# A change to a kernel

A Trainium2 kernel in Tile for eight cores. Each change is traced through the code before it is run; then its result is given, and at the end why.

## The inputs

From the reference program:

~~~python
kernel_name = 'mk_prb_d1_jaxref_r4_a9d5df'
~~~

The reference program's inputs, by name, type and shape, before any split over the cores:

~~~text
L0_attn_x: bfloat16 [8, 512, 256]
L0_attn_ln1_g: bfloat16 [256]
L0_attn_ln1_b: bfloat16 [256]
L0_attn_ln2_g: bfloat16 [256]
L0_attn_ln2_b: bfloat16 [256]
L0_attn_att_time_mix: bfloat16 [1, 1, 256]
L0_attn_att_combined_mix: bfloat16 [1, 1, 256]
L0_attn_time_decay: bfloat16 [256]
L0_attn_time_first: bfloat16 [256]
L0_attn_Wk: bfloat16 [256, 256]
L0_attn_Wv: bfloat16 [256, 256]
L0_attn_Wr: bfloat16 [256, 256]
L0_attn_Wo: bfloat16 [256, 256]
L0_attn_ffn_time_mix: bfloat16 [1, 1, 256]
L0_attn_ffn_combined_mix: bfloat16 [1, 1, 256]
L0_attn_Fk: bfloat16 [1024, 256]
L0_attn_Fv: bfloat16 [256, 1024]
L0_attn_Fr: bfloat16 [256, 256]
L0_ffn_norm_weight: bfloat16 [256]
L0_ffn_router_weight: bfloat16 [16, 256]
L0_ffn_router_bias: bfloat16 [16]
L0_ffn_fc1_weight: bfloat16 [16, 1024, 256]
L0_ffn_fc1_bias: bfloat16 [16, 1024]
L0_ffn_fc2_weight: bfloat16 [16, 256, 1024]
L0_ffn_fc2_bias: bfloat16 [16, 256]
~~~

## The kernel

This version passes the check below. Parts that the changes do not touch are left out, as marked.

~~~python
import numpy as np
import concourse.bass as bass
from concourse import mybir
BF = mybir.dt.bfloat16
F32 = mybir.dt.float32
I32 = mybir.dt.int32
U32 = mybir.dt.uint32
A = mybir.AluOpType
AF = mybir.ActivationFunctionType
AX = mybir.AxisListType
RG = [list(range(8))]
EPS = 1e-5
ROUNDS = 6
MESH = ("core_a", "core_b", "hbm")
def input_shard_spec():
    return {
# ... lines 17 to 19 left out
        "L0_ffn_fc2_weight": (MESH, None, None),
        "L0_ffn_fc2_bias": (MESH, None),
    }
def kernel(tc, ins, outs):
# ... lines 24 to 30 stand in the diff
            return pp.tile([128, 1024], BF, name="tp")
        def ps_sm():
            return pp.tile([128, 512], F32, name="sm")
        def ps_tk():
            return pp.tile([128, 512], F32, name="tk")
        def ps_mm():
            return pp.tile([128, 512], F32, name="mm")
# ... lines 38 to 50 stand in the diff
        NV = len(vnames)
        vrow = cp.tile([NV, 256], BF, name="vrow")
# ... lines 53 to 66 stand in the diff
        for e in range(2):
# ... lines 68 to 155 stand in the diff
            V.bn_stats(st[:, i, :], x[:, i, :])
        for i in range(4):
            V.bn_aggr(mv[:, i, :], st[:, i, :])
        vv = wp.tile([128, 4], F32, name="vv")
        V.tensor_scalar(out=vv[:], in0=mv[:, :, 1], scalar1=1.0 + EPS, scalar2=EPS * EPS, op0=A.mult, op1=A.add)
        s = wp.tile([128, 4], F32, name="s")
        G.tensor_tensor(out=s[:], in0=vv[:], in1=mhalf[:], op=A.pow)
        wp16 = wp.tile([16, 256], F32, name="wp16")
        V.tensor_tensor(out=wp16[:], in0=rw[:], in1=nw16[:], op=A.mult)
        sq = wp.tile([16, 256], F32, name="sq")
        ss = wp.tile([16, 1], F32, name="ss")
        S_.activation(sq[:], wp16[:], AF.Square, accum_out=ss[:])
# ... lines 168 to 174 stand in the diff
            T.transpose(wtp[:, k * 16:(k + 1) * 16], wp16[:, k * 128:(k + 1) * 128], idf[0:16, 0:16])
        whl = wp.tile([128, 2, 2, 16], BF, name="whl")
        wtv = wtp[:, 0:32].rearrange("p (k e) -> p k e", k=2)
        V.tensor_copy(whl[:, :, 0, :], wtv)
        V.tensor_tensor(out=whl[:, :, 1, :], in0=wtv, in1=whl[:, :, 0, :], op=A.subtract)
# ... lines 180 to 195 left out
        L = wp.tile([128, 4, 16], F32, name="L")
        mW = wp.tile([128, 4, 16], F32, name="mW")
        def b4(ap):
            return ap.unsqueeze(2).broadcast_to([128, 4, 16])
        def b16(ap):
            return ap.unsqueeze(1).broadcast_to([128, 4, 16])
# ... lines 202 to 208 stand in the diff
        V.tensor_copy(lt[:, 0:512], ltp[0:16, :])
        lr = wp.tile([16, 514], F32, name="lr")
        with tc.collective(replica_groups=RG, shared_outs=[lr[:]], sems=1) as cc:
            (rv,) = cc.sems
            inc = cc.remote_dma_broadcast_einops(lr[:], lt[:], remote_sem=rv, rearrange="R (S e) f -> S (R e) f")
# ... lines 214 to 284 stand in the diff
        inc_t = wp.tile([128, 64], F32, name="inc_t")
        V.tensor_tensor_scan(out=inc_t[:], data0=d0[:], data1=wpp[:, 64:128], initial=0.0, op0=A.mult, op1=A.add)
        exc = wp.tile([128, 2, 8, 4], F32, name="exc")
        exf = exc[:].rearrange("p e r i -> p (e r i)")
        V.tensor_tensor(out=exf, in0=inc_t[:], in1=wpp[:, 64:128], op=A.subtract)
        pos = wp.tile([128, 64], F32, name="pos")
# ... lines 291 to 362 stand in the diff
        T.transpose(vtp[:, 32:48], b1row[:], idb[0:16, 0:16])
        vc = cp.tile([128, 48], F32, name="vc")
        for k in range(2):
            V.tensor_copy(vc[:, k * 16:k * 16 + NV], vtp[:, k * 16:k * 16 + NV])
        V.tensor_copy(vc[:, 32:48], vtp[:, 32:48])
        def vec(n, k):
            return vc[:, k * 16 + n:k * 16 + n + 1]
        c1 = cp.tile([128, 2, 2], F32, name="c1")
        for blk, (tmi, cmi) in enumerate([(2, 3), (8, 9)]):
# ... lines 372 to 380 left out
        def transpose_w(name, nat, nb, nk, scale=None, eng=None):
            o = wp.tile([128, nk, nb * 128], BF, name=name)
            blocks = [(k, b) for k in range(nk) for b in range(nb)]
            for c0 in range(0, len(blocks), 8):
                tp = ps_tp()
                part = blocks[c0:c0 + 8]
                for n, (k, b) in enumerate(part):
                    T.transpose(tp[:, n * 128:(n + 1) * 128], nat[:, b, k * 128:(k + 1) * 128], idb[:])
                of = o[:].rearrange("p k c -> p (k c)")[:, c0 * 128:(c0 + len(part)) * 128]
                src = tp[:, 0:len(part) * 128]
                if scale is None:
                    if eng == "v":
                        V.tensor_copy(of, src)
                    else:
                        S_.copy(of, src)
                elif isinstance(scale, float):
                    S_.activation(of, src, AF.Copy, scale=scale)
                else:
# ... lines 399 to 431 stand in the diff
        V.memset(Ai[:, :, 0:1], 0.0)
        V.memset(Bi[:, :, 0:1], 0.0)
# ... lines 434 to 441 stand in the diff
            vp = ps_mm()
            for k in range(2):
                T.matmul(vp[:], wvT[:, k, m * 128:(m + 1) * 128], xm[:, k, :], start=k == 0, stop=k == 1)
            V.tensor_tensor(out=kv[:, m, :], in0=vp[:], in1=kk[:, m, :], op=A.mult)
            rpz = ps_mm()
            for k in range(2):
                T.matmul(rpz[:], wrT[:, k, m * 128:(m + 1) * 128], xm[:, k, :], start=k == 0, stop=k == 1)
            S_.activation(th[:, m, :], rpz[:], AF.Tanh, scale=0.5)
            V.tensor_tensor_scan(out=Bi[:, m, 1:513], data0=ed[:, m:m + 1].broadcast_to([128, 512]), data1=kk[:, m, :],
                                 initial=0.0, op0=A.mult, op1=A.add)
# ... lines 452 to 464 stand in the diff
        mv2 = wp.tile([128, 4, 2], F32, name="mv2")
# ... lines 466 to 468 left out
        for h in range(2):
            op = ps_mm()
            for i2 in range(2):
                i = 2 * h + i2
                reg = op[:, i2 * 256:(i2 + 1) * 256]
# ... lines 474 to 480 stand in the diff
            hs = slice(2 * h, 2 * h + 2)
            V.tensor_scalar(out=vv2[:, hs], in0=mv2[:, hs, 1], scalar1=EPS, scalar2=None, op0=A.add)
            G.tensor_tensor(out=s2[:, hs], in0=vv2[:, hs], in1=mhalf[:, hs], op=A.pow)
            V.scalar_tensor_tensor(out=ns2[:, hs], in0=mv2[:, hs, 0], scalar=-1.0, in1=s2[:, hs], op0=A.mult, op1=A.mult)
# ... lines 485 to 490 stand in the diff
                T.transpose(ztp2[:, k * 512 + i * 128:k * 512 + (i + 1) * 128], z2[:, i, k * 128:(k + 1) * 128], idb[:])
        X3 = wp.tile([128, 2, 514], BF, name="X3")
        V.memset(X3[:, :, 0:1], 0.0)
# ... lines 494 to 501 stand in the diff
            for k in range(2):
                T.matmul(fp[:], fkT[:, k, f * 128:(f + 1) * 128], xm2[:, k, :], start=k == 0, stop=k == 1)
# ... lines 504 to 511 stand in the diff
            rp2 = ps_mm()
            for i2 in range(2):
                i = 2 * h + i2
                for k in range(2):
                    T.matmul(rp2[:, i2 * 256:(i2 + 1) * 256], xm2[:, k, i * 128:(i + 1) * 128], frT[:, k, :], start=k == 0, stop=k == 1)
            S_.activation(th2[:, 2 * h:2 * h + 2, :].rearrange("p a f -> p (a f)"), rp2[:], AF.Tanh, scale=0.5)
            vp2 = ps_mm()
            for i2 in range(2):
                i = 2 * h + i2
                for f in range(8):
                    T.matmul(vp2[:, i2 * 256:(i2 + 1) * 256], k2[:, f, i * 128:(i + 1) * 128], fvT[:, f, :], start=f == 0, stop=f == 7)
# ... lines 523 to 592 stand in the diff
            for i2 in range(2):
                i = 2 * h + i2
                reg = ap_[:, i2 * 256:(i2 + 1) * 256]
                for n in range(8):
                    T.matmul(reg, ST[:, i, n, :], yr[:, n % 4, n // 4, :], start=n == 0, stop=False)
# ... lines 598 to 604 left out
        with tc.collective(replica_groups=RG, shared_outs=[fa[:]], sems=1) as cc:
            (rv,) = cc.sems
            inc = cc.remote_dma_broadcast_einops(fa[:], fin[:], remote_sem=rv, repeat="R p i f -> S p R i f")
            cc.wait_inc(rv, inc, acquire=[fa[:]])
        for r in range(8):
            eng = [SY, S_][r % 2]
            eng.dma_start(out=out[r].rearrange("(i p) f -> p i f", p=128), in_=fa[:, r])
~~~

## The check

Each version is built for the chip and then run in the instruction-level simulator with its race detector on. The run must end, and the outputs must be finite and agree with the reference within bounds. A version can fail by a data race, a semaphore race, a deadlock, NaN or inf, wrong values, a read of memory that it has not written, or a refusal by the build. The simulator fills memory that was never written with NaN and refuses most reads of bytes that still belong to an earlier tile. Tile gives a tile its slot at its first write; tiles of one tag take their slots in the order in which the code first writes them, while other ready work may be reordered; a deadlock over slots is found when the kernel is built.

## Change 1, to the kernel above

~~~diff
--- before.py
+++ after.py
@@ -24,7 +24,6 @@
     nc = tc.nc
     out = outs[0]
     V, S_, G, T, SY = nc.vector, nc.scalar, nc.gpsimd, nc.tensor, nc.sync
-    zall = nc.dram_tensor("zall", [4096, 256], BF)
     with tc.sbuf_pool(name="cst", bufs=1) as cp, tc.sbuf_pool(name="wk", bufs=1) as wp, \
             tc.sbuf_pool(name="rot", bufs=2) as rp, tc.psum_pool(name="ps", bufs=2) as pp:
         def ps_tp():
@@ -38,13 +37,16 @@
         x = wp.tile([128, 4, 256], BF, name="x")
         SY.dma_start(out=x[:], in_=ins["L0_attn_x"][0].rearrange("(i p) f -> p i f", p=128))
         rw = cp.tile([16, 256], BF, name="rw")
-        SY.dma_start(out=rw[:], in_=ins["L0_ffn_router_weight"][:, :])
+        S_.dma_start(out=rw[:], in_=ins["L0_ffn_router_weight"][:, :])
         nw16 = cp.tile([16, 256], BF, name="nw16")
-        SY.dma_start(out=nw16[:], in_=ins["L0_ffn_norm_weight"][:].unsqueeze(0).broadcast_to([16, 256]))
-        rb = cp.tile([128, 16], BF, name="rb")
-        SY.dma_start(out=rb[:], in_=ins["L0_ffn_router_bias"][:].unsqueeze(0).broadcast_to([128, 16]))
-        rbc = cp.tile([16, 1], BF, name="rbc")
-        SY.dma_start(out=rbc[:], in_=ins["L0_ffn_router_bias"][:].unsqueeze(1))
+        S_.dma_start(out=nw16[:], in_=ins["L0_ffn_norm_weight"][:].unsqueeze(0).broadcast_to([16, 256]))
+        def load_w(name, nb, cols, src):
+            t = wp.tile([128, nb, cols], BF, name=name)
+            SY.dma_start(out=t[:], in_=src.rearrange("(b p) f -> p b f", p=128))
+            return t
+        wk_n = load_w("wk_n", 2, 256, ins["L0_attn_Wk"][:, :])
+        wv_n = load_w("wv_n", 2, 256, ins["L0_attn_Wv"][:, :])
+        wr_n = load_w("wr_n", 2, 256, ins["L0_attn_Wr"][:, :])
         vnames = ["L0_attn_ln1_g", "L0_attn_ln1_b", "L0_attn_att_time_mix", "L0_attn_att_combined_mix",
                   "L0_attn_time_decay", "L0_attn_time_first", "L0_attn_ln2_g", "L0_attn_ln2_b",
                   "L0_attn_ffn_time_mix", "L0_attn_ffn_combined_mix", "L0_ffn_norm_weight"]
@@ -53,14 +55,7 @@
         for n, nm in enumerate(vnames):
             a = ins[nm]
             a = a[0] if len(a.shape) == 3 else a[:].unsqueeze(0)
-            SY.dma_start(out=vrow[n:n + 1, :], in_=a)
-        def load_w(name, nb, cols, src):
-            t = wp.tile([128, nb, cols], BF, name=name)
-            SY.dma_start(out=t[:], in_=src.rearrange("(b p) f -> p b f", p=128))
-            return t
-        wk_n = load_w("wk_n", 2, 256, ins["L0_attn_Wk"][:, :])
-        wv_n = load_w("wv_n", 2, 256, ins["L0_attn_Wv"][:, :])
-        wr_n = load_w("wr_n", 2, 256, ins["L0_attn_Wr"][:, :])
+            [S_, SY][n % 2].dma_start(out=vrow[n:n + 1, :], in_=a)
         wnat = wp.tile([128, 4, 2048], BF, name="wnat", tag="big16")
         f1_n = [wnat[:, e].rearrange("p (b f) -> p b f", b=8) for e in range(2)]
         f2_n = [wnat[:, 2 + e].rearrange("p (b f) -> p b f", b=2) for e in range(2)]
@@ -68,88 +63,29 @@
             SY.dma_start(out=f1_n[e], in_=ins["L0_ffn_fc1_weight"][e].rearrange("(b p) f -> p b f", p=128))
         b1row = cp.tile([16, 128], BF, name="b1row")
         SY.dma_start(out=b1row[:], in_=ins["L0_ffn_fc1_bias"][:, :].rearrange("e (b p) -> (e b) p", p=128))
-        b2row = [cp.tile([1, 256], BF, name=f"b2row{e}") for e in range(2)]
         for e in range(2):
-            SY.dma_start(out=b2row[e][:], in_=ins["L0_ffn_fc2_bias"][e:e + 1, :])
+            SY.dma_start(out=f2_n[e], in_=ins["L0_ffn_fc2_weight"][e].rearrange("(b p) f -> p b f", p=128))
         wo_n = load_w("wo_n", 2, 256, ins["L0_attn_Wo"][:, :])
         fk_n = load_w("fk_n", 8, 256, ins["L0_attn_Fk"][:, :])
         fr_n = load_w("fr_n", 2, 256, ins["L0_attn_Fr"][:, :])
-        for e in range(2):
-            SY.dma_start(out=f2_n[e], in_=ins["L0_ffn_fc2_weight"][e].rearrange("(b p) f -> p b f", p=128))
         fv_n = load_w("fv_n", 2, 1024, ins["L0_attn_Fv"][:, :])
+        b2row = cp.tile([1, 2, 256], BF, name="b2row")
+        SY.dma_start(out=b2row[:], in_=ins["L0_ffn_fc2_bias"][:, :].unsqueeze(0))
+        rb = cp.tile([128, 16], BF, name="rb")
+        SY.dma_start(out=rb[:], in_=ins["L0_ffn_router_bias"][:].unsqueeze(0).broadcast_to([128, 16]))
         idf = cp.tile([128, 128], F32, name="idf")
-        G.memset(idf[:], 1.0)
+        V.memset(idf[:], 1.0)
         G.affine_select(idf[:], idf[:], pattern=[[-1, 128]], compare_op=A.is_equal, fill=0.0, base=0, channel_multiplier=1)
         idb = cp.tile([128, 128], BF, name="idb")
         V.tensor_copy(idb[:], idf[:])
+        mhalf = cp.tile([128, 4], F32, name="mhalf")
+        V.memset(mhalf[:], -0.5)
+        phalf = cp.tile([16, 1], F32, name="phalf")
+        V.memset(phalf[:], 0.5)
         onesb = cp.tile([128, 128], BF, name="onesb")
         V.memset(onesb[:], 1.0)
         onesf = cp.tile([128, 128], F32, name="onesf")
         V.memset(onesf[:], 1.0)
-        mhalf = cp.tile([128, 4], F32, name="mhalf")
-        V.memset(mhalf[:], -0.5)
-        phalf = cp.tile([16, 1], F32, name="phalf")
-        V.memset(phalf[:], 0.5)
-        tri = cp.tile([128, 128], BF, name="tri")
-        G.affine_select(tri[:], onesb[:], pattern=[[1, 128]], compare_op=A.is_ge, fill=0.0, base=0, channel_multiplier=-1)
-        pidx = cp.tile([128, 1], I32, name="pidx")
-        G.iota(pidx[:], pattern=[[0, 1]], base=0, channel_multiplier=1)
-        pcol = cp.tile([128, 1], F32, name="pcol")
-        V.tensor_copy(pcol[:], pidx[:])
-        jint = cp.tile([128, 1], I32, name="jint")
-        V.tensor_scalar(out=jint[:], in0=pidx[:], scalar1=15, scalar2=None, op0=A.bitwise_and)
-        jcol = cp.tile([128, 1], F32, name="jcol")
-        V.tensor_copy(jcol[:], jint[:])
-        i16 = cp.tile([128, 16], I32, name="i16")
-        G.iota(i16[:], pattern=[[1, 16]], base=0, channel_multiplier=0)
-        f16 = cp.tile([128, 16], F32, name="f16")
-        V.tensor_copy(f16[:], i16[:])
-        jm = cp.tile([128, 16], F32, name="jm")
-        V.tensor_scalar(out=jm[:], in0=f16[:], scalar1=jcol[:], scalar2=None, op0=A.is_equal)
-        jmh = cp.tile([128, 16], F32, name="jmh")
-        V.tensor_scalar(out=jmh[:], in0=jm[:], scalar1=-0.5, scalar2=None, op0=A.mult)
-        eb = cp.tile([128, 128], F32, name="eb")
-        V.memset(eb[:], 0.0)
-        V.memset(eb[0:64, 0:64], 1.0)
-        V.memset(eb[64:128, 64:128], 1.0)
-        e2 = cp.tile([128, 2], F32, name="e2")
-        V.memset(e2[:], 0.0)
-        V.memset(e2[0:1, 0:1], 1.0)
-        V.memset(e2[64:65, 1:2], 1.0)
-        rsel = []
-        for h in range(2):
-            t = cp.tile([16, 2, 4, 16], F32, name=f"rsel{h}")
-            V.memset(t[:], 1.0)
-            G.affine_select(t[:], t[:], pattern=[[-1, 2], [-4, 4], [0, 16]], compare_op=A.is_equal, fill=0.0,
-                            base=-2 * h, channel_multiplier=1)
-            rsel.append(t)
-        i512 = rp.tile([128, 512], I32, name="i512", tag="itmp", bufs=1)
-        G.iota(i512[:], pattern=[[1, 512]], base=0, channel_multiplier=0)
-        f512 = cp.tile([128, 512], F32, name="f512")
-        V.tensor_copy(f512[:], i512[:])
-        i1664 = rp.tile([128, 16, 64], I32, name="i1664", tag="itmp", bufs=1)
-        G.iota(i1664[:], pattern=[[1, 16], [0, 64]], base=0, channel_multiplier=0)
-        oh_io = cp.tile([128, 16, 64], BF, name="oh_io")
-        G.tensor_copy(oh_io[:], i1664[:])
-        i1664 = rp.tile([128, 16, 64], I32, name="i1664b", tag="itmp", bufs=1)
-        G.iota(i1664[:], pattern=[[0, 16], [0, 2], [1, 32]], base=0, channel_multiplier=0)
-        ck_io = cp.tile([128, 16, 64], BF, name="ck_io")
-        G.tensor_copy(ck_io[:], i1664[:])
-        isl = rp.tile([128, 64, 8], I32, name="isl", tag="itmp", bufs=1)
-        G.iota(isl[:], pattern=[[1, 64], [0, 8]], base=1, channel_multiplier=0)
-        sl_io = cp.tile([128, 64, 8], BF, name="sl_io")
-        G.tensor_copy(sl_io[:], isl[:])
-        eq = []
-        for e in range(2):
-            for half in range(2):
-                t = cp.tile([32, 8, 16], BF, name=f"eq{e}{half}")
-                V.memset(t[:], 1.0)
-                G.affine_select(t[:], t[:], pattern=[[-2, 8], [0, 16]], compare_op=A.is_equal, fill=0.0,
-                                base=-16 * half - e, channel_multiplier=1)
-                eq.append(t)
-        d0 = cp.tile([128, 64], F32, name="d0")
-        V.memset(d0[:], 1.0)
-        V.memset(d0[:, 32:33], 0.0)
         st = wp.tile([128, 4, 6], F32, name="st")
         mv = wp.tile([128, 4, 2], F32, name="mv")
         for i in range(4):
@@ -168,7 +104,7 @@
         bnd = wp.tile([16, 1], F32, name="bnd")
         G.tensor_tensor(out=bnd[:], in0=ss[:], in1=phalf[:], op=A.pow)
         lt = wp.tile([16, 514], F32, name="lt")
-        V.scalar_tensor_tensor(out=lt[:, 512:513], in0=bnd[:], scalar=-16.16, in1=rbc[:], op0=A.mult, op1=A.add)
+        V.tensor_scalar(out=lt[:, 512:513], in0=bnd[:], scalar1=-16.16, scalar2=None, op0=A.mult)
         V.tensor_scalar(out=lt[:, 513:514], in0=bnd[:], scalar1=32.32 / 16.0, scalar2=None, op0=A.mult)
         wtp = ps_sm()
         for k in range(2):
@@ -202,7 +138,6 @@
         V.tensor_tensor(out=mW[:], in0=b4(mv[:, :, 0]), in1=b16(sumw[:]), op=A.mult)
         V.tensor_tensor(out=L[:], in0=lgp[:, 0:64].rearrange("p (i e) -> p i e", i=4), in1=mW[:], op=A.subtract)
         V.tensor_tensor(out=L[:], in0=L[:], in1=b4(s[:]), op=A.mult)
-        V.tensor_tensor(out=L[:], in0=L[:], in1=b16(rb[:]), op=A.add)
         ltp = ps_sm()
         for i in range(4):
             T.transpose(ltp[0:16, i * 128:(i + 1) * 128], L[:, i, :], idf[:])
@@ -214,71 +149,115 @@
             cc.wait_inc(rv, inc, acquire=[lr[:]])
         ns = wp.tile([128, 4], F32, name="ns")
         V.scalar_tensor_tensor(out=ns[:], in0=mv[:, :, 0], scalar=-1.0, in1=s[:], op0=A.mult, op1=A.mult)
+        zf = wp.tile([128, 4, 256], F32, name="zf", tag="t4a")
         z = wp.tile([128, 4, 256], BF, name="z")
-        for i in range(4):
-            V.tensor_scalar(out=z[:, i, :], in0=x[:, i, :], scalar1=s[:, i:i + 1], scalar2=ns[:, i:i + 1], op0=A.mult, op1=A.add)
-        zview = zall[:, :].rearrange("(c p) f -> p c f", p=128)
-        with tc.collective(replica_groups=RG, shared_outs=[zview], sems=1) as cc:
-            (rv,) = cc.sems
-            inc = cc.remote_dma_broadcast_einops(zview, z[:], remote_sem=rv, repeat="R p i f -> S p (R i) f")
-            cc.wait_inc(rv, inc, acquire=[zview])
-        mx = wp.tile([128, 4], F32, name="mx")
-        V.tensor_reduce(out=mx[:], in_=L[:], axis=AX.X, op=A.max)
-        dl = wp.tile([128, 4, 16], F32, name="dl")
-        V.tensor_tensor(out=dl[:], in0=L[:], in1=b4(mx[:]), op=A.subtract)
-        pe = wp.tile([128, 4, 16], F32, name="pe")
-        S_.activation(pe[:], dl[:], AF.Exp)
+        zl = wp.tile([128, 4, 256], BF, name="zl")
+        for i in range(4):
+            S_.activation(zf[:, i, :], x[:, i, :], AF.Identity, scale=s[:, i:i + 1], bias=ns[:, i:i + 1])
+        for i in range(4):
+            V.tensor_copy(z[:, i, :], zf[:, i, :])
+            G.tensor_tensor(out=zl[:, i, :], in0=zf[:, i, :], in1=z[:, i, :], op=A.subtract)
+        pidx = cp.tile([128, 1], I32, name="pidx")
+        G.iota(pidx[:], pattern=[[0, 1]], base=0, channel_multiplier=1)
+        jint = cp.tile([128, 1], I32, name="jint")
+        V.tensor_scalar(out=jint[:], in0=pidx[:], scalar1=15, scalar2=None, op0=A.bitwise_and)
+        jcol = cp.tile([128, 1], F32, name="jcol")
+        V.tensor_copy(jcol[:], jint[:])
+        rsel = []
+        for h in range(2):
+            t = cp.tile([16, 2, 4, 16], F32, name=f"rsel{h}")
+            V.memset(t[:], 1.0)
+            G.affine_select(t[:], t[:], pattern=[[-1, 2], [-4, 4], [0, 16]], compare_op=A.is_equal, fill=0.0,
+                            base=-2 * h, channel_multiplier=1)
+            rsel.append(t)
+        eb = cp.tile([128, 128], F32, name="eb")
+        V.memset(eb[:], 0.0)
+        V.memset(eb[0:64, 0:64], 1.0)
+        V.memset(eb[64:128, 64:128], 1.0)
+        sjp = ps_sm()
+        jt = cp.tile([128, 128], F32, name="jt")
+        V.tensor_scalar(out=jt[:], in0=onesf[:], scalar1=jcol[:], scalar2=None, op0=A.mult)
+        T.transpose(sjp[:, 0:128], jt[:], idf[:])
+        sj = cp.tile([128, 128], F32, name="sj")
+        V.scalar_tensor_tensor(out=sj[:], in0=sjp[:, 0:128], scalar=jcol[:], in1=eb[:], op0=A.is_equal, op1=A.mult)
+        sjh = cp.tile([128, 128], F32, name="sjh")
+        V.tensor_scalar(out=sjh[:], in0=sj[:], scalar1=-0.5, scalar2=None, op0=A.mult)
+        em = cp.tile([128, 2], F32, name="em")
+        V.memset(em[:], 1.0)
+        for sg, b_ in ((1, 0), (-1, 16)):
+            G.affine_select(em[:], em[:], pattern=[[-64 * sg, 2]], compare_op=A.is_gt, fill=0.0, base=b_, channel_multiplier=sg)
+        e16 = cp.tile([16, 2], F32, name="e16")
+        V.memset(e16[:], 1.0)
+        G.affine_select(e16[:], e16[:], pattern=[[-1, 2]], compare_op=A.is_equal, fill=0.0, base=0, channel_multiplier=1)
+        tri = cp.tile([128, 128], BF, name="tri")
+        G.affine_select(tri[:], onesb[:], pattern=[[1, 128]], compare_op=A.is_ge, fill=0.0, base=0, channel_multiplier=-1)
+        d0 = cp.tile([128, 64], F32, name="d0")
+        V.memset(d0[:], 1.0)
+        V.memset(d0[:, 32:33], 0.0)
+        isl = rp.tile([128, 64], I32, name="isl", bufs=1)
+        G.iota(isl[:], pattern=[[1, 64]], base=1, channel_multiplier=0)
+        sl_io = cp.tile([128, 64, 16], BF, name="sl_io")
+        S_.copy(sl_io[:], isl[:].unsqueeze(2).broadcast_to([128, 64, 16]))
+        hp_ = tc.high_priority()
+        hp_.__enter__()
         P0, P1 = ps_tk(), ps_tk()
+        rs0 = rsel[0][:].rearrange("r a b c -> r (a b c)")
+        rs1 = rsel[1][:].rearrange("r a b c -> r (a b c)")
         ini = ps_sm()
-        T.matmul(ini[:, 0:2], rsel[0][:].rearrange("r a b c -> r (a b c)"), lr[:, 512:514], start=True, stop=True)
-        T.matmul(P0[:], rsel[0][:].rearrange("r a b c -> r (a b c)"), lr[:, 0:512], start=True, stop=True)
-        T.matmul(P1[:], rsel[1][:].rearrange("r a b c -> r (a b c)"), lr[:, 0:512], start=True, stop=True)
-        tkp = ps_sm()
-        for i in range(4):
-            T.transpose(tkp[:, i * 16:(i + 1) * 16], lr[:, i * 128:(i + 1) * 128], idf[0:16, 0:16])
-        ltk = wp.tile([128, 2, 8, 4], F32, name="ltk")
-        V.tensor_copy(ltk[:].rearrange("p e r i -> p i r e"), tkp[:, 0:64].rearrange("p (i r e) -> p i r e", i=4, r=8))
-        steps = wp.tile([128, ROUNDS + 1], F32, name="steps")
-        los = wp.tile([128, ROUNDS + 1], F32, name="los")
-        V.tensor_copy(los[:, 0:1], ini[:, 0:1])
-        V.tensor_copy(steps[:, 0:1], ini[:, 1:2])
-        for r in range(1, ROUNDS + 1):
-            V.tensor_scalar(out=steps[:, r:r + 1], in0=steps[:, 0:1], scalar1=1.0 / 16 ** r, scalar2=None, op0=A.mult)
+        T.matmul(ini[:, 0:2], rs0, lr[:, 512:514], start=True, stop=True)
+        T.matmul(P0[:], rs0, lr[:, 0:512], start=True, stop=True)
+        T.matmul(P1[:], rs1, lr[:, 0:512], start=True, stop=True)
+        step = wp.tile([128, ROUNDS], F32, name="step")
+        J = wp.tile([128, ROUNDS], F32, name="J")
+        se = wp.tile([128, ROUNDS, 2], F32, name="se")
+        lo0 = wp.tile([128, 1], F32, name="lo0")
+        V.tensor_copy(lo0[:], ini[:, 0:1])
+        V.tensor_copy(step[:, 0:1], ini[:, 1:2])
+        V.tensor_tensor(out=J[:, 0:1], in0=jcol[:], in1=step[:, 0:1], op=A.mult)
         thr = wp.tile([128, ROUNDS], F32, name="thr")
-        V.scalar_tensor_tensor(out=thr[:, 0:1], in0=jcol[:], scalar=steps[:, 0:1], in1=los[:, 0:1], op0=A.mult, op1=A.add)
+        V.tensor_tensor(out=thr[:, 0:1], in0=J[:, 0:1], in1=lo0[:], op=A.add)
+        for r in range(1, ROUNDS):
+            V.tensor_scalar(out=step[:, r:r + 1], in0=step[:, 0:1], scalar1=1.0 / 16 ** r, scalar2=None, op0=A.mult)
+        V.tensor_scalar(out=J[:], in0=step[:], scalar1=jcol[:], scalar2=None, op0=A.mult)
+        for e in range(2):
+            V.tensor_scalar(out=se[:, :, e], in0=step[:], scalar1=em[:, e:e + 1], scalar2=None, op0=A.mult)
+        l16e = wp.tile([16, 2], F32, name="l16e")
+        V.tensor_scalar(out=l16e[:], in0=e16[:], scalar1=lr[:, 512:513], scalar2=None, op0=A.mult)
         cD = wp.tile([128, ROUNDS], F32, name="cD")
         cA = wp.tile([128, ROUNDS], F32, name="cA")
-        nn = wp.tile([128, ROUNDS], F32, name="nn")
+        bs = wp.tile([128, ROUNDS, 2], F32, name="bs")
         for r in range(ROUNDS):
             jk = rp.tile([128, 512], BF, name="jk")
             V.tensor_scalar(out=jk[:], in0=P0[:], scalar1=thr[:, r:r + 1], scalar2=None, op0=A.is_ge, op1=A.add,
                             accum_out=cD[:, r:r + 1])
             jk2 = rp.tile([128, 512], BF, name="jk2")
             S_.activation(jk2[:], P1[:], AF.Sign, bias=thr[:, r:r + 1], scale=-1.0, accum_out=cA[:, r:r + 1])
-            r1 = rp.tile([128, 16], F32, name="r1")
-            V.tensor_scalar(out=r1[:], in0=jm[:], scalar1=cD[:, r:r + 1], scalar2=None, op0=A.mult)
-            r2 = rp.tile([128, 16], F32, name="r2")
-            V.scalar_tensor_tensor(out=r2[:], in0=jmh[:], scalar=cA[:, r:r + 1], in1=r1[:], op0=A.mult, op1=A.add)
             cnt = ps_sm()
-            T.matmul(cnt[:, 0:16], eb[:], r2[:], start=True, stop=True)
-            jk3 = rp.tile([128, 16], F32, name="jk3")
-            V.tensor_scalar(out=jk3[:, 0:15], in0=cnt[:, 1:16], scalar1=-768.0, scalar2=None, op0=A.is_ge, op1=A.add,
-                            accum_out=nn[:, r:r + 1])
-            V.scalar_tensor_tensor(out=los[:, r + 1:r + 2], in0=nn[:, r:r + 1], scalar=steps[:, r:r + 1],
-                                   in1=los[:, r:r + 1], op0=A.mult, op1=A.add)
+            T.matmul(cnt[:, 0:1], sj[:], cD[:, r:r + 1], start=True, stop=False)
+            T.matmul(cnt[:, 0:1], sjh[:], cA[:, r:r + 1], start=False, stop=True)
+            V.scalar_tensor_tensor(out=bs[:, r, :], in0=cnt[:, 0:1].broadcast_to([128, 2]), scalar=-768.0, in1=se[:, r, :],
+                                   op0=A.is_ge, op1=A.mult)
             if r + 1 < ROUNDS:
-                V.scalar_tensor_tensor(out=thr[:, r + 1:r + 2], in0=jcol[:], scalar=steps[:, r + 1:r + 2],
-                                       in1=los[:, r + 1:r + 2], op0=A.mult, op1=A.add)
-        re = wp.tile([128, 2], F32, name="re")
-        V.tensor_scalar(out=re[:], in0=e2[:], scalar1=los[:, ROUNDS:ROUNDS + 1], scalar2=None, op0=A.mult)
+                lop = ps_sm()
+                n_ = 0
+                T.matmul(lop[:, 0:1], rs0, lr[:, 512:513], start=True, stop=False)
+                for r_ in range(r + 1):
+                    for e in range(2):
+                        n_ += 1
+                        T.matmul(lop[:, 0:1], eb[:], bs[:, r_, e:e + 1], start=False, stop=n_ == 2 * r + 2)
+                V.tensor_tensor(out=thr[:, r + 1:r + 2], in0=J[:, r + 1:r + 2], in1=lop[:, 0:1], op=A.add)
         t2p = ps_sm()
-        T.matmul(t2p[:, 0:2], onesf[:], re[:], start=True, stop=True)
-        t2 = wp.tile([128, 2], F32, name="t2")
-        V.tensor_copy(t2[:], t2p[:, 0:2])
+        T.matmul(t2p[:, 0:2], onesf[0:16, :], l16e[:], start=True, stop=False)
+        for r in range(ROUNDS):
+            T.matmul(t2p[:, 0:2], onesf[:], bs[:, r, :], start=False, stop=r == ROUNDS - 1)
+        tkp = ps_sm()
+        for i in range(4):
+            T.transpose(tkp[:, i * 16:(i + 1) * 16], lr[:, i * 128:(i + 1) * 128], idf[0:16, 0:16])
+        ltk = wp.tile([128, 2, 8, 4], F32, name="ltk")
+        V.tensor_copy(ltk[:].rearrange("p e r i -> p i r e"), tkp[:, 0:64].rearrange("p (i r e) -> p i r e", i=4, r=8))
         mask = wp.tile([128, 64], BF, name="mask")
-        for e in range(2):
-            V.tensor_scalar(out=mask[:, e * 32:(e + 1) * 32], in0=ltk[:, e].rearrange("p r i -> p (r i)"),
-                            scalar1=t2[:, e:e + 1], scalar2=None, op0=A.is_ge)
+        V.tensor_tensor(out=mask[:].rearrange("p (e c) -> p e c", e=2), in0=ltk[:].rearrange("p e r i -> p e (r i)"),
+                        in1=t2p[:, 0:2].unsqueeze(2).broadcast_to([128, 2, 32]), op=A.is_ge)
         wpp = ps_sm()
         T.matmul(wpp[:, 64:128], onesb[:], mask[:], start=True, stop=True)
         T.matmul(wpp[:, 0:64], tri[:], mask[:], start=True, stop=True)
@@ -291,72 +270,43 @@
         V.tensor_tensor(out=pos[:], in0=exf, in1=wpp[:, 0:64], op=A.add)
         sel = wp.tile([128, 64], F32, name="sel")
         V.scalar_tensor_tensor(out=sel[:], in0=pos[:], scalar=256.0, in1=mask[:], op0=A.is_le, op1=A.mult)
-        psel = wp.tile([128, 64], F32, name="psel")
-        V.tensor_tensor(out=psel[:], in0=pos[:], in1=sel[:], op=A.mult)
-        qi = wp.tile([128, 64], I32, name="qi")
-        V.tensor_scalar(out=qi[:], in0=psel[:], scalar1=-1.0, scalar2=None, op0=A.add)
-        hl = wp.tile([128, 2, 64], I32, name="hl")
-        V.tensor_scalar(out=hl[:, 0, :], in0=qi[:], scalar1=4, scalar2=None, op0=A.arith_shift_right)
-        V.tensor_scalar(out=hl[:, 1, :], in0=qi[:], scalar1=15, scalar2=None, op0=A.bitwise_and)
-        hlb = wp.tile([128, 2, 64], BF, name="hlb")
-        V.tensor_copy(hlb[:], hl[:])
         loc = wp.tile([128, 64], F32, name="loc")
         V.tensor_tensor(out=loc[:].rearrange("p (a i) -> p a i", i=4), in0=pos[:].rearrange("p (a i) -> p a i", i=4),
                         in1=exc[:].rearrange("p e r i -> p (e r) i")[:, :, 0:1].broadcast_to([128, 16, 4]), op=A.subtract)
-        locb = wp.tile([128, 64], BF, name="locb")
-        V.tensor_tensor(out=locb[:], in0=loc[:], in1=sel[:], op=A.mult)
         cms = wp.tile([128, 8, 4, 2], BF, name="cms")
-        V.tensor_copy(cms[:].rearrange("p r i e -> p e r i"), locb[:].rearrange("p (e r i) -> p e r i", e=2, r=8))
-        OH = wp.tile([128, 16, 64], BF, name="OH")
-        V.tensor_tensor(out=OH[:], in0=oh_io[:], in1=hlb[:, 0, :].unsqueeze(1).broadcast_to([128, 16, 64]), op=A.is_equal)
-        B = wp.tile([128, 4, 16, 64], BF, name="B", tag="b8")
-        V.tensor_tensor(out=B[:, 3], in0=oh_io[:], in1=hlb[:, 1, :].unsqueeze(1).broadcast_to([128, 16, 64]), op=A.is_equal)
-        S_.activation(B[:, 0], B[:, 3], AF.Copy, scale=pcol[:])
-        V.tensor_tensor(out=B[:, 1], in0=B[:, 3], in1=ck_io[:], op=A.mult)
-        V.tensor_tensor(out=B[:, 2], in0=B[:, 3], in1=locb[:].unsqueeze(1).broadcast_to([128, 16, 64]), op=A.mult)
-        OHv = OH[:].rearrange("p h (e c) -> p h e c", e=2)
-        Bv = B[:, 0:3].rearrange("p a l (e c) -> p (a l) e c", e=2)
-        rip = ps_sm()
-        for c in range(32):
-            T.matmul(rip[0:32, 0:96], OHv[:, :, :, c], Bv[:, :, :, c], start=c == 0, stop=c == 31)
-        rib = wp.tile([32, 3, 16, 2], BF, name="rib")
-        V.tensor_copy(rib[:].rearrange("p a l e -> p (a l e)"), rip[0:32, 0:96])
-        ixp = ps_sm()
-        for q in range(4):
-            T.matmul(ixp[:, q * 48:(q + 1) * 48], eq[q][:].rearrange("r b l -> r (b l)"),
-                     rib[:, :, :, q // 2], start=True, stop=True)
-        ixm = wp.tile([128, 12, 16], F32, name="ixm")
-        V.tensor_tensor(out=ixm[:], in0=ixp[:, 0:192].rearrange("p (a l) -> p a l", l=16),
-                        in1=jm[:].unsqueeze(1).broadcast_to([128, 12, 16]), op=A.mult)
-        att = wp.tile([128, 4, 3], F32, name="att")
-        V.tensor_reduce(out=att[:].rearrange("p q a -> p (q a)"), in_=ixm[:], axis=AX.X, op=A.add)
-        tok = wp.tile([128, 4], U32, name="tok")
-        V.scalar_tensor_tensor(out=tok[:], in0=att[:, :, 1], scalar=128.0, in1=att[:, :, 0], op0=A.mult, op1=A.add)
-        gt = [wp.tile([128, 256], BF, name=f"gt{q}") for q in range(4)]
-        for q in range(4):
-            G.indirect_dma_start(out=gt[q][:], out_offset=None, in_=zall[:, :],
-                                 in_offset=bass.IndirectOffsetOnAxis(ap=tok[:, q:q + 1], axis=0))
-        ci = wp.tile([128, 4], I32, name="ci")
-        V.tensor_copy(ci[:], att[:, :, 1])
-        li = wp.tile([128, 4], I32, name="li")
-        V.tensor_scalar(out=li[:], in0=att[:, :, 2], scalar1=-1.0, scalar2=None, op0=A.add)
-        ri = wp.tile([128, 4], I32, name="ri")
-        V.tensor_scalar(out=ri[:], in0=ci[:], scalar1=2, scalar2=None, op0=A.arith_shift_right)
-        mi = wp.tile([128, 4], I32, name="mi")
-        V.tensor_scalar(out=mi[:], in0=li[:], scalar1=4, scalar2=None, op0=A.arith_shift_right)
-        l16 = wp.tile([128, 4], I32, name="l16")
-        V.tensor_scalar(out=l16[:], in0=li[:], scalar1=15, scalar2=None, op0=A.bitwise_and)
-        dd = wp.tile([128, 4], F32, name="dd")
-        V.scalar_tensor_tensor(out=dd[:], in0=mi[:], scalar=128.0, in1=l16[:], op0=A.mult, op1=A.add)
-        V.scalar_tensor_tensor(out=dd[:], in0=ri[:], scalar=16.0, in1=dd[:], op0=A.mult, op1=A.add)
-        PM = wp.tile([128, 4, 512], BF, name="PM")
-        for q in range(4):
-            V.tensor_scalar(out=PM[:, q, :], in0=f512[:], scalar1=dd[:, q:q + 1], scalar2=None, op0=A.is_equal)
+        V.tensor_tensor(out=cms[:].rearrange("p r i e -> p e r i"), in0=loc[:].rearrange("p (e r i) -> p e r i", e=2, r=8),
+                        in1=sel[:].rearrange("p (e r i) -> p e r i", e=2, r=8), op=A.mult)
         cmr = wp.tile([128, 8, 4, 2], BF, name="cmr")
         with tc.collective(replica_groups=RG, shared_outs=[cmr[:]], sems=1) as cc:
             (rv,) = cc.sems
             inc = cc.remote_dma_broadcast_einops(cmr[:], cms[:], remote_sem=rv, rearrange="R p S i e -> S p R i e")
             cc.wait_inc(rv, inc, acquire=[cmr[:]])
+        cm = wp.tile([128, 4, 16], BF, name="cm")
+        V.tensor_copy(cm[:].rearrange("p i (r e) -> p r i e", e=2), cmr[:])
+        SM = wp.tile([128, 4, 64, 16], BF, name="SM")
+        dp = [[ps_tk() for _ in range(2)], [ps_sm() for _ in range(2)]]
+        for i in range(4):
+            V.tensor_tensor(out=SM[:, i], in0=sl_io[:], in1=cm[:, i, :].unsqueeze(1).broadcast_to([128, 64, 16]), op=A.is_equal)
+            for k in range(2):
+                for h in range(2):
+                    T.matmul(dp[k][h][:], z[:, i, k * 128:(k + 1) * 128],
+                             SM[:, i, h * 32:(h + 1) * 32, :].rearrange("p l c -> p (l c)"), start=i == 0, stop=i == 3)
+        xs_ = wp.tile([128, 8, 2, 2, 64], BF, name="xs_")
+        for k in range(2):
+            for h in range(2):
+                o_ = xs_[:, :, k, :, h * 32:(h + 1) * 32]
+                i_ = dp[k][h][:].rearrange("p (l r e) -> p r e l", r=8, e=2)
+                if h == 0:
+                    S_.copy(o_, i_)
+                else:
+                    V.tensor_copy(o_, i_)
+        xr = wp.tile([128, 8, 2, 2, 64], BF, name="xr")
+        with tc.collective(replica_groups=RG, shared_outs=[xr[:]], sems=1) as cc:
+            (rv,) = cc.sems
+            inc = cc.remote_dma_broadcast_einops(xr[:].rearrange("p r k e l -> p r (k e l)"), xs_[:].rearrange("p r k e l -> p r (k e l)"),
+                                                 remote_sem=rv, rearrange="R p S f -> S p R f")
+            cc.wait_inc(rv, inc, acquire=[xr[:]])
+        hp_.__exit__(None, None, None)
         vtp = ps_tp()
         for k in range(2):
             T.transpose(vtp[:, k * 16:k * 16 + NV], vrow[:, k * 128:(k + 1) * 128], idb[0:NV, 0:NV])
@@ -399,33 +349,39 @@
                     assert nb == 8
                     S_.activation(of, src, AF.Copy, scale=scale(c0 // 8))
             return o
-        ztp = ps_tp()
-        for i in range(4):
-            for k in range(2):
-                T.transpose(ztp[:, k * 512 + i * 128:k * 512 + (i + 1) * 128], z[:, i, k * 128:(k + 1) * 128], idb[:])
-        X1 = wp.tile([128, 2, 514], BF, name="X1")
+        X1 = wp.tile([128, 2, 514], F32, name="X1")
+        X1b = wp.tile([128, 2, 512], BF, name="X1b")
         V.memset(X1[:, :, 0:1], 0.0)
         V.memset(X1[:, :, 513:514], 0.0)
         for k in range(2):
-            S_.activation(X1[:, k, 1:513], ztp[:, k * 512:(k + 1) * 512], AF.Identity, scale=vec(0, k), bias=vec(1, k))
-        def mix(name, X, blk, tmi, cmi):
-            xm = wp.tile([128, 2, 512], BF, name=name)
-            for k in range(2):
-                t = rp.tile([128, 512], BF, name="mixt")
-                V.tensor_scalar(out=t[:], in0=X[:, k, 1:513], scalar1=vec(tmi, k), scalar2=None, op0=A.mult)
+            zp = ps_mm()
+            for i in range(4):
+                for n, part in enumerate((z, zl)):
+                    T.matmul(zp[:, i * 128:(i + 1) * 128], part[:, i, k * 128:(k + 1) * 128], idb[:], start=n == 0, stop=n == 1)
+            S_.activation(X1[:, k, 1:513], zp[:], AF.Identity, scale=vec(0, k), bias=vec(1, k))
+            V.tensor_scalar(out=X1b[:, k, :], in0=zp[:], scalar1=vec(0, k), scalar2=vec(1, k), op0=A.mult, op1=A.add)
+        def mix(xm, X, blk, tmi, cmi, dt):
+            for k in range(2):
+                t = rp.tile([128, 512], dt, name=f"mixt{blk}")
+                S_.activation(t[:], X[:, k, 1:513], AF.Copy, scale=vec(tmi, k))
                 if k == 0:
                     V.scalar_tensor_tensor(out=xm[:, 0, :], in0=X[:, 0, 0:512], scalar=c1[:, blk, 0:1], in1=t[:], op0=A.mult, op1=A.add)
                 else:
-                    t2_ = rp.tile([128, 512], BF, name="mixt2")
+                    t2_ = rp.tile([128, 512], dt, name=f"mixu{blk}", bufs=1)
                     V.scalar_tensor_tensor(out=t2_[:], in0=X[:, 1, 0:512], scalar=c1[:, blk, 1:2], in1=t[:], op0=A.mult, op1=A.add)
                     V.scalar_tensor_tensor(out=xm[:, 1, :], in0=X[:, 1, 2:514], scalar=vec(cmi, 1), in1=t2_[:], op0=A.mult, op1=A.add)
-            return xm
         wkT = transpose_w("wkT", wk_n, 2, 2)
         wvT = transpose_w("wvT", wv_n, 2, 2)
         wrT = transpose_w("wrT", wr_n, 2, 2)
-        xm = mix("xm", X1, 0, 2, 3)
-        kk = wp.tile([128, 2, 512], F32, name="kk", tag="t4a")
-        kv = wp.tile([128, 2, 512], F32, name="kv", tag="t4b")
+        xmf = wp.tile([128, 2, 512], F32, name="xmf", tag="t4b")
+        mix(xmf, X1, 0, 2, 3, F32)
+        xm = wp.tile([128, 2, 512], BF, name="xm")
+        xml = wp.tile([128, 2, 512], BF, name="xml")
+        for k in range(2):
+            V.tensor_copy(xm[:, k, :], xmf[:, k, :])
+            G.tensor_tensor(out=xml[:, k, :], in0=xmf[:, k, :], in1=xm[:, k, :], op=A.subtract)
+        kk = wp.tile([128, 2, 512], F32, name="kk")
+        kv = wp.tile([128, 2, 512], F32, name="kv")
         th = wp.tile([128, 2, 512], BF, name="th")
         Ai = wp.tile([128, 2, 513], F32, name="Ai")
         Bi = wp.tile([128, 2, 513], F32, name="Bi")
@@ -434,8 +390,8 @@
         ys = wp.tile([128, 2, 512], BF, name="ys")
         for m in range(2):
             kp = ps_mm()
-            for k in range(2):
-                T.matmul(kp[:], wkT[:, k, m * 128:(m + 1) * 128], xm[:, k, :], start=k == 0, stop=k == 1)
+            for n, (part, k) in enumerate([(xm, 0), (xm, 1), (xml, 0), (xml, 1)]):
+                T.matmul(kp[:], wkT[:, k, m * 128:(m + 1) * 128], part[:, k, :], start=n == 0, stop=n == 3)
             km = rp.tile([128, 512], F32, name="km")
             V.tensor_scalar(out=km[:], in0=kp[:], scalar1=60.0, scalar2=None, op0=A.min)
             S_.activation(kk[:, m, :], km[:], AF.Exp)
@@ -452,13 +408,15 @@
             den = rp.tile([128, 512], F32, name="den")
             V.scalar_tensor_tensor(out=den[:], in0=kk[:, m, :], scalar=eu[:, m:m + 1], in1=Bi[:, m, 0:512], op0=A.mult, op1=A.add)
             rec = rp.tile([128, 512], F32, name="rec")
-            V.reciprocal(out=rec[:], in_=den[:])
+            for c in range(8):
+                V.reciprocal(out=rec[:, c * 64:(c + 1) * 64], in_=den[:, c * 64:(c + 1) * 64])
             V.tensor_tensor_scan(out=Ai[:, m, 1:513], data0=ed[:, m:m + 1].broadcast_to([128, 512]), data1=kv[:, m, :],
                                  initial=0.0, op0=A.mult, op1=A.add)
             num = rp.tile([128, 512], F32, name="num")
             V.scalar_tensor_tensor(out=num[:], in0=kv[:, m, :], scalar=eu[:, m:m + 1], in1=Ai[:, m, 0:512], op0=A.mult, op1=A.add)
-            V.scalar_tensor_tensor(out=num[:], in0=th[:, m, :], scalar=1.0, in1=num[:], op0=A.add, op1=A.mult)
-            V.tensor_tensor(out=ys[:, m, :], in0=num[:], in1=rec[:], op=A.mult)
+            G.tensor_scalar(out=th[:, m, :], in0=th[:, m, :], scalar1=1.0, scalar2=None, op0=A.add)
+            G.tensor_tensor(out=rec[:], in0=rec[:], in1=th[:, m, :], op=A.mult)
+            G.tensor_tensor(out=ys[:, m, :], in0=num[:], in1=rec[:], op=A.mult)
         woT = transpose_w("woT", wo_n, 2, 2, scale=0.5)
         z2 = wp.tile([128, 4, 256], BF, name="z2")
         st2 = wp.tile([128, 4, 6], F32, name="st2")
@@ -474,7 +432,7 @@
                 for k in range(2):
                     T.matmul(reg, ys[:, k, i * 128:(i + 1) * 128], woT[:, k, :], start=k == 0, stop=False)
                 for k in range(2):
-                    T.matmul(op[:, i2 * 256 + k * 128:i2 * 256 + (k + 1) * 128], X1[:, k, 1 + i * 128:1 + (i + 1) * 128], idb[:],
+                    T.matmul(op[:, i2 * 256 + k * 128:i2 * 256 + (k + 1) * 128], X1b[:, k, i * 128:(i + 1) * 128], idb[:],
                              start=False, stop=k == 1)
                 V.bn_stats(st2[:, i, :], reg)
                 V.bn_aggr(mv2[:, i, :], st2[:, i, :])
@@ -485,6 +443,59 @@
             for i2 in range(2):
                 i = 2 * h + i2
                 S_.activation(z2[:, i, :], op[:, i2 * 256:(i2 + 1) * 256], AF.Identity, scale=s2[:, i:i + 1], bias=ns2[:, i:i + 1])
+        f1T = [transpose_w(f"f1T{e}", f1_n[e], 8, 2, scale=lambda k: vec(10, k)) for e in range(2)]
+        f2T = [transpose_w(f"f2T{e}", f2_n[e], 2, 8, eng="v") for e in range(2)]
+        fkT = transpose_w("fkT", fk_n, 8, 2)
+        frT = transpose_w("frT", fr_n, 2, 2)
+        fvT = transpose_w("fvT", fv_n, 2, 8, scale=0.5)
+        ysend = wp.tile([128, 4, 2, 256], BF, name="ysend", tag="t4a")
+        hall = wp.tile([128, 2, 8, 512], BF, name="hall", tag="big16")
+        for e in range(2):
+            h_ = hall[:, e]
+            for f in range(8):
+                hp = ps_tk()
+                for k in range(2):
+                    T.matmul(hp[:], f1T[e][:, k, f * 128:(f + 1) * 128], xr[:, :, k, e, :], start=k == 0, stop=k == 1)
+                S_.activation(h_[:, f, :].rearrange("p (l r) -> p r l", r=8), hp[:].rearrange("p (r l) -> p r l", r=8), AF.Gelu, bias=vc[:, 32 + e * 8 + f:33 + e * 8 + f])
+            for m2 in range(2):
+                yp = ps_sm()
+                for mi_ in range(2):
+                    mt = 2 * m2 + mi_
+                    reg = yp[:, mi_ * 256:(mi_ + 1) * 256]
+                    T.matmul(reg, onesb[0:1, :], b2row[:, e, :], start=True, stop=False)
+                    for f in range(8):
+                        T.matmul(reg, h_[:, f, mt * 128:(mt + 1) * 128], f2T[e][:, f, :], start=False, stop=f == 7)
+                V.tensor_copy(ysend[:, m2 * 2:m2 * 2 + 2, e, :], yp[:].rearrange("p (m f) -> p m f", m=2))
+        yr = wp.tile([128, 4, 2, 256], BF, name="yr", tag="t4b")
+        with tc.collective(replica_groups=RG, shared_outs=[yr[:]], sems=1) as cc:
+            (rv,) = cc.sems
+            inc = cc.remote_dma_broadcast_einops(yr[:], ysend[:], remote_sem=rv, rearrange="R (l S) m e f -> S (l R) m e f")
+            cc.wait_inc(rv, inc, acquire=[yr[:]])
+        Lb = wp.tile([128, 4, 16], F32, name="Lb")
+        V.tensor_tensor(out=Lb[:], in0=L[:], in1=b16(rb[:]), op=A.add)
+        mx = wp.tile([128, 4], F32, name="mx")
+        V.tensor_reduce(out=mx[:], in_=Lb[:], axis=AX.X, op=A.max)
+        V.tensor_tensor(out=Lb[:], in0=Lb[:], in1=b4(mx[:]), op=A.subtract)
+        pe = wp.tile([128, 4, 16], F32, name="pe")
+        S_.activation(pe[:], Lb[:], AF.Exp)
+        gp = wp.tile([128, 4, 16], F32, name="gp")
+        msk = wp.tile([128, 4, 16], F32, name="msk")
+        V.tensor_scalar(out=msk[:], in0=cm[:], scalar1=0.0, scalar2=None, op0=A.is_gt)
+        V.tensor_tensor(out=gp[:], in0=pe[:], in1=msk[:], op=A.mult)
+        gs = wp.tile([128, 4], F32, name="gs")
+        V.tensor_reduce(out=gs[:], in_=gp[:], axis=AX.X, op=A.add)
+        V.tensor_scalar(out=gs[:], in0=gs[:], scalar1=1e-37, scalar2=None, op0=A.max)
+        V.reciprocal(out=gs[:], in_=gs[:])
+        gb = wp.tile([128, 4, 16], BF, name="gb")
+        V.tensor_tensor(out=gb[:], in0=gp[:], in1=b4(gs[:]), op=A.mult)
+        ST = wp.tile([128, 4, 8, 128], BF, name="ST")
+        for i in range(4):
+            V.tensor_tensor(out=SM[:, i], in0=SM[:, i], in1=gb[:, i, :].unsqueeze(1).broadcast_to([128, 64, 16]), op=A.mult)
+            sv = SM[:, i].rearrange("p l (r e) -> p e l r", e=2)
+            stp = ps_tp()
+            for n in range(8):
+                T.transpose(stp[:, n * 128:(n + 1) * 128], sv[:, n // 4, (n % 4) * 16:(n % 4 + 1) * 16, :], idb[:])
+            S_.copy(ST[:, i].rearrange("p n t -> p (n t)"), stp[:])
         ztp2 = ps_tp()
         for i in range(4):
             for k in range(2):
@@ -494,8 +505,8 @@
         V.memset(X3[:, :, 513:514], 0.0)
         for k in range(2):
             S_.activation(X3[:, k, 1:513], ztp2[:, k * 512:(k + 1) * 512], AF.Identity, scale=vec(6, k), bias=vec(7, k))
-        xm2 = mix("xm2", X3, 1, 8, 9)
-        fkT = transpose_w("fkT", fk_n, 8, 2)
+        xm2 = wp.tile([128, 2, 512], BF, name="xm2")
+        mix(xm2, X3, 1, 8, 9, BF)
         k2 = wp.tile([128, 8, 512], BF, name="k2")
         for f in range(8):
             fp = ps_mm()
@@ -504,8 +515,6 @@
             rl = rp.tile([128, 512], BF, name="rl")
             S_.activation(rl[:], fp[:], AF.Relu)
             V.tensor_tensor(out=k2[:, f, :], in0=rl[:], in1=rl[:], op=A.mult)
-        frT = transpose_w("frT", fr_n, 2, 2)
-        fvT = transpose_w("fvT", fv_n, 2, 8, scale=0.5)
         th2 = wp.tile([128, 4, 256], BF, name="th2")
         sk = wp.tile([128, 4, 256], F32, name="sk")
         for h in range(2):
@@ -523,70 +532,6 @@
             V.scalar_tensor_tensor(out=sk[:, 2 * h:2 * h + 2, :].rearrange("p a f -> p (a f)"),
                                    in0=th2[:, 2 * h:2 * h + 2, :].rearrange("p a f -> p (a f)"), scalar=1.0,
                                    in1=vp2[:], op0=A.add, op1=A.mult)
-        f1T = [transpose_w(f"f1T{e}", f1_n[e], 8, 2, scale=lambda k: vec(10, k)) for e in range(2)]
-        f2T = [transpose_w(f"f2T{e}", f2_n[e], 2, 8, eng="v") for e in range(2)]
-        ysend = wp.tile([128, 4, 2, 256], BF, name="ysend", tag="t4a")
-        for e in range(2):
-            gtp = ps_tp()
-            for half in range(2):
-                for k in range(2):
-                    T.transpose(gtp[:, k * 256 + half * 128:k * 256 + (half + 1) * 128], gt[2 * e + half][:, k * 128:(k + 1) * 128], idb[:])
-            zs = rp.tile([128, 2, 256], BF, name="zs")
-            V.tensor_copy(zs[:].rearrange("p k t -> p (k t)"), gtp[:, 0:512])
-            h_ = rp.tile([128, 8, 256], BF, name="h_")
-            for f2 in range(4):
-                hp = ps_tk()
-                for fi in range(2):
-                    f = f2 * 2 + fi
-                    for k in range(2):
-                        T.matmul(hp[:, fi * 256:(fi + 1) * 256], f1T[e][:, k, f * 128:(f + 1) * 128], zs[:, k, :], start=k == 0, stop=k == 1)
-                    S_.activation(h_[:, f, :], hp[:, fi * 256:(fi + 1) * 256], AF.Gelu, bias=vc[:, 32 + e * 8 + f:33 + e * 8 + f])
-            yp = ps_tk()
-            for half in range(2):
-                reg = yp[:, half * 256:(half + 1) * 256]
-                for f in range(8):
-                    T.matmul(reg, h_[:, f, half * 128:(half + 1) * 128], f2T[e][:, f, :], start=f == 0, stop=False)
-                T.matmul(reg, onesb[0:1, :], b2row[e][:], start=False, stop=True)
-            yb = rp.tile([128, 2, 256], BF, name="yb")
-            V.tensor_copy(yb[:].rearrange("p h f -> p (h f)"), yp[:])
-            for m2 in range(2):
-                wpz = ps_tk()
-                for mi_ in range(2):
-                    mt = m2 * 2 + mi_
-                    for half in range(2):
-                        T.matmul(wpz[:, mi_ * 256:(mi_ + 1) * 256], PM[:, 2 * e + half, mt * 128:(mt + 1) * 128], yb[:, half, :],
-                                 start=half == 0, stop=half == 1)
-                V.tensor_copy(ysend[:, m2 * 2:m2 * 2 + 2, e, :], wpz[:].rearrange("p (m f) -> p m f", m=2))
-        yr = wp.tile([128, 4, 2, 256], BF, name="yr", tag="t4b")
-        with tc.collective(replica_groups=RG, shared_outs=[yr[:]], sems=1) as cc:
-            (rv,) = cc.sems
-            inc = cc.remote_dma_broadcast_einops(yr[:], ysend[:], remote_sem=rv, rearrange="R (S l) m e f -> S (l R) m e f")
-            cc.wait_inc(rv, inc, acquire=[yr[:]])
-        cm = wp.tile([128, 4, 2, 8], BF, name="cm")
-        V.tensor_copy(cm[:].rearrange("p i e r -> p r i e"), cmr[:])
-        gp = wp.tile([128, 4, 2, 8], F32, name="gp")
-        V.scalar_tensor_tensor(out=gp[:].rearrange("p i e r -> p i (e r)"), in0=cm[:].rearrange("p i e r -> p i (e r)"), scalar=0.0,
-                               in1=pe[:].rearrange("p i (r e) -> p i e r", e=2), op0=A.is_gt, op1=A.mult) if False else None
-        msk = wp.tile([128, 4, 2, 8], F32, name="msk")
-        V.tensor_scalar(out=msk[:], in0=cm[:], scalar1=0.0, scalar2=None, op0=A.is_gt)
-        V.tensor_tensor(out=gp[:], in0=pe[:].rearrange("p i (r e) -> p i e r", e=2), in1=msk[:], op=A.mult)
-        gs = wp.tile([128, 4], F32, name="gs")
-        V.tensor_reduce(out=gs[:], in_=gp[:].rearrange("p i e r -> p i (e r)"), axis=AX.X, op=A.add)
-        V.tensor_scalar(out=gs[:], in0=gs[:], scalar1=1e-37, scalar2=None, op0=A.max)
-        V.reciprocal(out=gs[:], in_=gs[:])
-        gb = wp.tile([128, 4, 2, 8], BF, name="gb")
-        V.tensor_tensor(out=gb[:].rearrange("p i e r -> p i (e r)"), in0=gp[:].rearrange("p i e r -> p i (e r)"), in1=b4(gs[:]), op=A.mult)
-        SM = wp.tile([128, 4, 2, 512], BF, name="SM", tag="b8")
-        ST = wp.tile([128, 4, 8, 128], BF, name="ST")
-        for i in range(4):
-            for e in range(2):
-                sv = SM[:, i, e, :].rearrange("p (l r) -> p l r", r=8)
-                V.tensor_tensor(out=sv, in0=sl_io[:], in1=cm[:, i, e, :].unsqueeze(1).broadcast_to([128, 64, 8]), op=A.is_equal)
-                V.tensor_tensor(out=sv, in0=sv, in1=gb[:, i, e, :].unsqueeze(1).broadcast_to([128, 64, 8]), op=A.mult)
-            stp = ps_tp()
-            for n in range(8):
-                T.transpose(stp[:, n * 128:(n + 1) * 128], SM[:, i, n // 4, (n % 4) * 128:(n % 4 + 1) * 128], idb[:])
-            S_.copy(ST[:, i].rearrange("p n t -> p (n t)"), stp[:])
         fin = wp.tile([128, 4, 256], BF, name="fin")
         for h in range(2):
             ap_ = ps_mm()
~~~

### Trace

1. The diff, in order.
 - H1: `zall` goes. H2: loads change queue and order; `rbc` and the bias in `lt[:, 512]` go; `b2row` becomes one [1,2,256] tile.
 - H3: most constants move later; the iota tables `f16`, `f512`, `oh_io` and `ck_io`, and `eq`, `jm`, `e2` go. H4: `L` loses the bias.
 - H5: `zf` (tag t4a), `zl`, `sj`, `sjh`, `em`, `e16`; the search sums in PSUM (`cnt`, `lop`, `t2p`, tag sm); indirect gather and `PM` are replaced by `SM` one-hot matmuls into `dp` (2 tk, 2 sm banks) and an `xr` exchange.
 - H6: `X1` in F32, `X1b`, `xmf` (t4b), `xml`; `kk`, `kv` untagged. H7: reciprocal in 8 pieces, three GpSimd ops. H8: the FFN moves up, with `hall` (big16), `ysend` (t4a), `yr` (t4b); gate and `ST` rebuilt.

2. Removed names. `zall`, `tok`, `gt`, `PM`, `jm`, `los`, `pe`'s old source `dl`: the printed later code reads `ST`, `yr`, `sk`-side tiles only. `rb` is read only by `Lb`, after its DMA. The waits that go belong to the `zall` collective and the gathers, both without remaining readers. Lines 180-195, 372-380 and 598-604 are left out and unchanged.

3. Bias. Does a search on unbiased `L` pick the same tokens? The bias is constant per expert, and the bound is -16.16·|w| with a range of 32.32·|w|, centred on unbiased logits. The order inside one expert is unchanged. The softmax takes `Lb = L + rb`, so the gate keeps the bias.

4. Search layout. `rsel[0]` keeps row = a + 4b, so partition 64a+16b+j carries expert a, source 2b; `P1` has source 2b+1. `sjp[p,q]` is `jcol[q]`; comparing with `jcol[p]` and multiplying by `eb` gives same half, same j. Thus `cnt[q]` sums four `cD` minus half of four `cA`. Each P1 count is 256 - cA/2, four of them add 1024, and count ≥ 256 is ≥ -768, matching `scalar=-768.0`.

5. `em`: p - 64e > 0 and 16 - p + 64e > 0 leave p = 64e+1..64e+15, that is j = 1..15 of b = 0. `bs[:, r, e]` is one step for each passing j, so its sum is the old `nn * steps`. `lop` for r=0 has one start and two adds, stop at n_=2; r=4 has ten adds, stop at n_=10. With `eb` each half gets its own sum; `t2p[:, e]` takes row e through `e16` and six `bs` columns. `bs` round 5 is written before the last matmul reads it. `J[:, 0:1]` is rewritten with equal values after `thr` 0 has read it; Tile tracks that.

6. PSUM bits: can a start in one group wipe another? The Trainium skill's PSUM page says that a first matmul clears the bits of the whole bank in the quadrants written. `cnt`, `lop`, `t2p` are one group per tile. In `zp` the groups for i=0..3 finish before the next starts. In `yp`, mi_=0 has run to f=7 before mi_=1 starts. The four `dp` tiles, open together over i, lie in four banks. K=16 followed by K=128 in one bank uses overlapping array rows, on the in-order TensorE. No partial sum is lost.

7. Slots. sm order from `sjp` on: `sjp`, `ini`, `cnt0`, `lop0`, ..., `lop4`, `cnt5`, `t2p`, `tkp`, `wpp`, `dp[1][0]`, `dp[1][1]`, `yp`. `cnt0` needs `sjp` gone (read by `sj`), `lop0` needs `ini` gone (read by `lo0`, `step`). `wpp` takes one of the slots freed by `ltk` and `mask`. The two `dp` need `tkp`/`t2p` and `wpp` gone: `inc_t`, `exc`, `pos` precede `cms`, which precedes `SM`. tk: `P0`, `P1` die in round 5; `dp[0]` then, `hp` after `xs_`. There is no cycle.

8. SBUF tags with one buffer. t4a: `zf` is last read by `z`/`zl`, then `ysend`. t4b: `xmf` is last read by `xm`/`xml`, then `yr`. big16: `wnat` is last read by all `f1T`, `f2T` transposes, coded before `hall`. Could a peer land `yr` early on `xmf`? The collective names `shared_outs=[yr[:]]`, and its ready signals are what peers wait for; `xmf`'s readers need nothing of that exchange.

9. Space. Added in bytes: `zl` 2048, `X1` 2056, `X1b` 2048, `xml` 2048, `kk`+`kv` 8192, `xs_`+`xr` 8192, `sl_io` 1024, mix tiles 5120, `jt`/`sj`/`sjh` 1536, small ones about 400: 32664. Gone: `f512` 2048, itmp 3840 net of `isl`, `oh_io`+`ck_io` 4096, `eq` 1024, `OH` 2048, `PM` 4096, `gt` 2048, `zs` 2048, `h_` 8192, `yb` 2048: 31488, and over 3000 in `hl`, `ixm`, `qi`, `r1` and the like. The total shrinks, so it fits where the passing version fitted.

10. Dispatch. `SM[tok, i, l, c]` is 1 where `cm` equals l+1, c = 2r+e. `dp[k][h]` has 32·16 = 512 columns, one bank. `i_` read as `p r e l` matches `o_`, the slice of `xs_` [p, r, k, e, l]. The exchange sends [:, S] and fills [:, R]. `xr[:, :, k, e, :]` gives 8·64 = 512 moving columns (r, l). The Gelu writes `(l r)`. Unselected slots are zero columns, finite after Gelu, and nothing reads unwritten bytes.

11. Return. Block mt holds l = 16mt..16mt+15 with partition 8·l' + S. `R (l S) -> S (l R)` takes partitions S, S+8, ..., a single step on dim 0. The receiver has 8·l' + R. `ST` transposes `sv[:, n // 4, 16 of l, :]`, partition 8·l' + r; l step 16 and r step 2 merge to step 2 over 128. It meets `yr[:, n % 4, n // 4]`. At n=0, 5 and 7 (mt, e) is (0,0), (1,1), (3,1) on both sides. The in-place gate product on `SM` follows the `dp` matmuls that read it.

12. Operand rules. GpSimd's new inputs `zf`, `z`, `xmf`, `xm`, `th`, `rec`, `num` are all SBUF. VectorE instructions take one PSUM tensor each: `cnt`, `lop`, `t2p`, `sjp`. The `cms` product merges r and i to step 2, leaving two free dims. `S_.copy` from I32, `is_gt` in `affine_select` and `tc.high_priority()` are builder matters; the Trainium skill does not say that they are refused.

13. Numbers. z+zl and xm+xml give the key path more precision. `th + 1` now rounds to bf16, a small error. Six rounds resolve 32.32·|w|/16^6, as before.

14. No fault survives. The riskiest new access is the pair of `dp` sm banks opened behind `wpp`, closed by the `pos` read that precedes `cms`. The remaining doubt is the builder's acceptance of the new forms and near-ties in the threshold. The forecast is a pass.

Verdict before the run: it passes the check (chance of passing: 77 in 100).

### Result

The version passed the check.

## Why change 1 passed

A near version read memory that it had not written, or went out of bounds:

~~~text
concourse.bass_interp.WorkerFailure: Worker process crashed during simulation: 1 (exit code 1), 2 (exit code 1), 3 (exit code 1), 4 (exit code 1), 5 (exit code 1), 6 (exit code 1), 7 (exit code 1), 8 (exit code 1)
Worker 1 raised RuntimeError: Attempt to read data for sbuf tensor sl_io_299 (id: 60) accessed memory that's uninitialized
(The other workers' errors are in this exception's `raised`, and on stderr.)
~~~

From that version to this one:

~~~diff
--- before.py
+++ after.py
@@ -198,4 +198,5 @@
         G.iota(isl[:], pattern=[[1, 64]], base=1, channel_multiplier=0)
         sl_io = cp.tile([128, 64, 16], BF, name="sl_io")
+        S_.copy(sl_io[:], isl[:].unsqueeze(2).broadcast_to([128, 64, 16]))
         hp_ = tc.high_priority()
         hp_.__enter__()
@@ -307,5 +308,4 @@
             cc.wait_inc(rv, inc, acquire=[xr[:]])
         hp_.__exit__(None, None, None)
-        V.tensor_copy(sl_io[:], isl[:].unsqueeze(2).broadcast_to([128, 64, 16]))
         vtp = ps_tp()
         for k in range(2):
~~~

The place that could most easily have broken is the slot table `sl_io`. The change moves its construction, together with other constants such as `tri` and `d0`, to just before the search, and the dispatch loop reads it before the exchange of `xr`:

`V.tensor_tensor(out=SM[:, i], in0=sl_io[:], in1=cm[:, i, :]...`

What keeps this right is `S_.copy(sl_io[:], isl[:].unsqueeze(2).broadcast_to([128, 64, 16]))`, written directly after `sl_io` is created and ahead of that loop. `isl` is filled by `G.iota` just before. The copy fills all 64 by 16 elements per partition, so the comparison finds the values 1 to 64 in every column, and Tile has an earlier write on which to make the read wait.

In the near version the only writer was a `V.tensor_copy` after `hp_.__exit__(None, None, None)`, hence after the four `SM` products in the code. Dependencies follow code order, so the read had no producer and the late copy could only become a writer that follows the readers. The message names `sl_io_299` as uninitialized, which matches the two differing lines; the reading instruction is not named, and the `SM` product is the likely one. The rule that a tile must be written in the code before its first read comes from the code and the message.

On a chip. No chip run of this version is shown, and a pass in the simulator leaves that open.

The trace in hindsight. The forecast was right. Step 10 decides the dispatch, but it covers the table only with "nothing reads unwritten bytes", naming neither the writer of `sl_io` nor its place before the `SM` loop; step 12 mentions `S_.copy` from I32 only as an operand question. The line that matters was thus passed over.

Recounted: the -768 threshold in step 4, ten adds for r=4 in step 5, and step 9's listed sums of 32664 and 31488 hold.

The result settles step 12's doubts: the builder accepts the I32 copy, the `is_gt` select and `tc.high_priority()`. It also settles the near-tie doubt in step 14 for these inputs. Steps 2 and 9 rest partly on left-out lines.

To carry over. When a change moves the building of a constant table closer to its use, find the first read of that table in code order and check that a line above it writes every element read.
